# A change to a kernel

A Trainium2 kernel in raw Bass. Each change is traced through the code before it is run; then its result is given, and at the end why.

## The inputs

The reference program's inputs, by name, type and shape:

~~~text
x: float32 [4, 512, 512]
ctx_1024: float32 [4, 512, 256]
L0_attn_w_q: float32 [512, 512]
L0_attn_w_k: float32 [512, 512]
L0_attn_w_v: float32 [512, 512]
L0_attn_w_o: float32 [512, 512]
L0_xattn_in_proj_w: float32 [512, 256]
L0_xattn_conv_w: float32 [512, 4]
L0_xattn_conv_b: float32 [512]
L0_xattn_x_proj_w: float32 [48, 512]
L0_xattn_dt_proj_w: float32 [512, 16]
L0_xattn_dt_proj_b: float32 [512]
L0_xattn_A_log: float32 [512, 16]
L0_xattn_D: float32 [512]
L0_ffn_router_w: float32 [8, 512]
L0_ffn_w_gate: float32 [8, 352, 512]
L0_ffn_w_up: float32 [8, 352, 512]
L0_ffn_w_down: float32 [8, 512, 352]
~~~

## The kernel

This version passes the check below. Parts that the changes do not touch are left out, as marked.

~~~python
from contextlib import ExitStack
import concourse.bass as bass
from concourse import mybir
P = 128
NB, S, E = 4, 512, 512
KT = E // P
TOK = NB * S
TT = TOK // P
TB = S // P
HD, HG = 32, 4
NG = 4
NST = 16
DCX, KC = 256, 2
DC = 4
DR = 16
NBC = 2 * NST
XR = 3 * NBC + DR
TURNS = NB * NG
NE, FI = 8, 352
FK = 3
FL = FI - 2 * P
TILES = (2 * TOK) // P + NE
EPS = 1e-5
ROUND = 1.5 * 2.0**23
# ... lines 25 to 31 stand in the diff
F32 = mybir.dt.float32
BF16 = mybir.dt.bfloat16
I32 = mybir.dt.int32
U32 = mybir.dt.uint32
# ... lines 36 to 45 left out
NDA, NBS, NH, NHC, NPT = 4, 4, 3, 4, 3
class Chain:
    def __init__(self, eng, sem):
        self.eng, self.sem, self.done, self.at, self.n, self.per = eng, sem, 0, 0, 0, None
    def turn(self, i, per):
        self.at, self.n, self.per = i * per + self.done, 0, per
# ... lines 52 to 54 left out
        self.at = self.done
    def mark(self, ins):
        ins.then_inc(self.sem, 1)
# ... lines 58 to 61 left out
    def link(self, ins):
        self.eng.wait_ge(self.sem, self.mark(ins))
def apart(eng, steps):
    eng.sem_inc(steps, 1)
def decoder_layer(nc, x, ctx_t, w_attn_t, in_w_t, ssm_par, xp_t, dt_w_t, router_t, wg_t, wu_t, wd_t,
                  k_square, k_sel, k_shift, k_head, k_route, out):
    x_tok = x.rearrange("b (t p) c -> b p t c", p=P)
    with ExitStack() as ctx:
        base = (nc.sbuf_base + 63) // 64 * 64
        def at(name, offset, shape, dt):
            return nc.alloc_sbuf_tensor_at(name, shape, dt, offset=base + int(offset))
        def psum(name, shape, dt):
            return ctx.enter_context(nc.psum_tensor(name, shape, dt))
        def sem(name):
            return ctx.enter_context(nc.semaphore(name))
# ... lines 77 to 103 left out
        f_junk = at("f_junk", 0, [P, KT, E], F32)
        f_xc = at("f_xc", 8 * KB, [P, TB, E], F32)
        f_xm = at("f_xm", 16 * KB, [P, TB, E], F32)
        f_xq = at("f_xq", 24 * KB, [P, TB, E], BF16)
        f_dg = at("f_dg", 28 * KB, [P, TB, P], F32)
        f_ctx = at("f_ctx", 30 * KB, [P, NB, KC, S], F32)
        f_xp = at("f_xp", 46 * KB, [P, NG, S + DC - 1], F32)
        f_cv = at("f_cv", 55 * KB, [P, 2, S], F32)
        f_r1 = at("f_r1", 134 * KB, [P, S], F32)
        uy = at("uy", 88 * KB, [P, TURNS, S], F32)
        w_stage = at("w_stage", 88 * KB, [P, 4, KT, E], F32)
        bcs = at("bcs", 120 * KB, [3 * NBC, TOK], BF16)
        dt_w = at("dt_w", 124 * KB, [XR, E], F32)
        in_w = at("in_w", 126 * KB, [P, KC, E], F32)
        h = at("h", 126 * KB, [P, NH, S], F32)
        xp_w = at("xp_w", 130 * KB, [P, NG, XR], F32)
        Du = at("Du", 134 * KB, [P, S], F32)
        qz = [at("qz0", 86 * KB, [P, S], F32), at("qz1", 132 * KB, [P, S], F32)]
        zeros = at("zeros", 132 * KB, [P, E], F32)
        j_z = at("j_z", 120 * KB, [P, TB, E], F32)
        j_x = at("j_x", 128 * KB, [P, TB, E], F32)
        wT = at("wT", 136 * KB, [P, 4, KT, E], BF16)
# ... lines 126 to 132 stand in the diff
        identB = take("identB", [P, P], BF16, 256)
        maskQ = take("maskQ", [P, P], BF16, 256)
        maskK = take("maskK", [P, P], BF16, 256)
        triB = take("triB", [P, P], BF16, 256)
# ... lines 137 to 139 left out
        sel = take("sel", [3 * NBC, NBC, P], BF16, 8 * KB)
        shift = take("shift", [P, HG, P], BF16, KB)
        par = take("par", [P, NG, DC + 3 + NST], F32, 384)
        negA = take("negA", [P, NG, NST], F32, 256)
# ... lines 144 to 167 left out
        xd = at("xd", 199 * KB, [XR, TOK], F32)
# ... lines 169 to 218 left out
        slots_x = nc.dram_tensor("slots_x", (TILES * P, E), F32, kind="Internal").ap()
        slots_y = nc.dram_tensor("slots_y", (TILES * P, E), F32, kind="Internal").ap()
        d_const, d_ssm, d_ctx = sem("d_const"), sem("d_ssm"), [sem("d_ctx0"), sem("d_ctx1")]
        d_w = [sem(f"d_w{i}") for i in range(4)]
        d_x = [sem(f"d_x{i}") for i in range(NB)]
# ... lines 224 to 235 stand in the diff
            sem, ("dA_done", "B_ps", "B_ev", "dBu_done", "scan_done", "C_ps", "hC_done", "y_acc",
                  "y_ev", "Du_done"))
        q_ps, q_ev, k_ps, k_ev, v_ps, v_ev, s_ps, max_done, mhl_done, mT_ps, mT_ev = map(
            sem, ("q_ps", "q_ev", "k_ps", "k_ev", "v_ps", "v_ev", "s_ps", "max_done", "mhl_done",
                  "mT_ps", "mT_ev"))
        sum_done = sem("sum_done")
        q16_done, k16_done, qz_done = sem("q16_done"), sem("k16_done"), sem("qz_done")
        st_ps, exp_done, pv_done, o_ev, dtw_ev = map(sem, ("st_ps", "exp_done", "pv_done", "o_ev", "dtw_ev"))
        main_done = sem("main_done")
        d_jx, j_used, j_quant, j_tr, j_trev, j_proj, j_x1, j_stats, j_rstd, j_silu, j_zt, j_gate, j_x2 = map(
            sem, ("d_jx", "j_used", "j_quant", "j_tr", "j_trev", "j_proj", "j_x1", "j_stats", "j_rstd",
                  "j_silu", "j_zt", "j_gate", "j_x2"))
        j_stats2, j_rstd2, j_nm2, j_norm, j_nt, j_ntev, j_lg, j_lgev = map(
            sem, ("j_stats2", "j_rstd2", "j_nm2", "j_norm", "j_nt", "j_ntev", "j_lg", "j_lgev"))
        r_c, r_exp, r_mask, r_rank, r_slots, r_norm = map(
            sem, ("r_c", "r_exp", "r_mask", "r_rank", "r_slots", "r_norm"))
        sc_done = [sem(f"sc_done{i}") for i in range(4)]
        d_wg, d_wu, d_wd = sem("d_wg"), sem("d_wu"), sem("d_wd")
        d_ex = [sem("d_ex0"), sem("d_ex1")]
        d_ey = [sem("d_ey0"), sem("d_ey1")]
        hi_done, w_split, e_hi = sem("hi_done"), sem("w_split"), sem("e_hi")
        e_tr, e_trev, e_g, e_silu, e_act, e_at, e_atev, e_d, e_dev = map(
            sem, ("e_tr", "e_trev", "e_g", "e_silu", "e_act", "e_at", "e_atev", "e_d", "e_dev"))
        vf_ones = sem("vf_ones")
        g_row = [sem(f"g_row{i}") for i in range(4)]
        o_done = sem("o_done")
        d_out = [sem(f"d_out{i}") for i in range(4)]
        block = ctx.enter_context(nc.Block())
        @block.sync
        def _(sp):
            def load_w(w):
                sp.dma_start(w_stage[:, w], w_attn_t[w].rearrange("(k p) o -> p k o", p=P)).then_inc(d_w[w], 16)
            def load_x(b):
                sp.dma_start(xa[:, b * TB:(b + 1) * TB], x_tok[b]).then_inc(d_x[b], 16)
            def load_ctx(b):
                sp.dma_start(f_ctx[:, b], ctx_t[b].rearrange("(k p) l -> p k l", p=P)).then_inc(d_ctx[b > 0], 16)
            load_w(0)
            sp.dma_start(c_sq[:], k_square.rearrange("k p c -> p k c")).then_inc(d_const, 16)
            load_x(0)
            sp.dma_start(c_sel[:], k_sel).then_inc(d_const, 16)
            sp.dma_start(c_shift[:], k_shift).then_inc(d_const, 16)
            sp.dma_start(headm[:], k_head).then_inc(d_const, 16)
            sp.dma_start(par[:], ssm_par.rearrange("(g p) c -> p g c", p=P)).then_inc(d_ssm, 16)
            sp.dma_start(in_w[:], in_w_t.rearrange("(k p) o -> p k o", p=P)).then_inc(d_ssm, 16)
            load_ctx(0)
            sp.dma_start(dt_w[:], dt_w_t).then_inc(d_ssm, 16)
            sp.dma_start(xp_w[:], xp_t.rearrange("(g p) c -> p g c", p=P)).then_inc(d_ssm, 16)
            sp.dma_start(rw[:], router_t.rearrange("(k p) e -> p k e", p=P)).then_inc(d_const, 16)
            for w in range(1, 4):
                load_w(w)
            for b in range(1, NB):
                load_x(b)
                load_ctx(b)
            sp.wait_ge(zeroed, 1)
            sp.dma_start(slots_x.rearrange("(t p) c -> p t c", p=P),
                         zeros[:, None, :].broadcast_to([P, TILES, E])).then_inc(d_zero, 16)
            sp.wait_ge(main_done, 4)
            for b in range(NB):
                sp.wait_ge(j_used, b + 1)
                sp.dma_start(j_x[:], x_tok[b]).then_inc(d_jx, 16)
                w, w_t, done = ((wg, wg_t, d_wg), (wu, wu_t, d_wu))[b // 2]
# ... lines 297 to 303 stand in the diff
            sp.dma_start(wd[0:FL, :, 2], wd_t[:, 2 * P:FI, :].rearrange("e p o -> p e o")).then_inc(d_wd, 16)
            for c in range(4):
                sp.wait_ge(sc_done[c], 8 * TT)
            slots_xt = slots_x.rearrange("(t p) c -> t p c", p=P)
            with sp.Fori(0, TILES // 2) as i:
                for c in range(2):
                    sp.wait_ge(e_tr, i * 2 + c + 1)
                    sp.dma_start(e_x[:, c], slots_xt[i * 2 + c]).then_inc(d_ex[c], 16)
            for c in range(4):
                sp.wait_ge(d_out[c], 16 * (TT // 4))
        @block.gpsimd
        def _(pool):
            own = Chain(pool, pool_own)
            nc.gpsimd.memset(zeros[:], 0.0).then_inc(zeroed, 1)
            nc.gpsimd.memset(onesF[:], 1.0).then_inc(consts, 1)
# ... lines 319 to 327 stand in the diff
                    own.link(nc.gpsimd.tensor_tensor(sp_ab[:], sp_u1[:], sp_one[:, 0:1].broadcast_to([P, S]), ALU.subtract))
                elif part == 1:
                    own.link(nc.gpsimd.tensor_tensor(sp_ex[:], sp_ex[:], sp_ab[:], ALU.subtract))
                elif part == 2:
                    pool.wait_ge(dt_relu, i)
                    own.link(nc.gpsimd.tensor_tensor(sp_ab[:], sp_ex[:], du[:, par_], ALU.add))
                elif part == 3:
                    pool.wait_ge(dt_ln, i)
                    own.link(nc.gpsimd.tensor_tensor(delta[:, par_], delta[:, par_], sp_ab[:], ALU.add))
                    pool.sem_inc(dt_done, 1)
                else:
                    nc.gpsimd.tensor_tensor(du[:, par_], delta[:, par_], uy[:, nx], ALU.mult).then_inc(du_done, 1)
# ... lines 340 to 343 left out
            with pool.Fori(0, TURNS // 2) as pair:
              own.turn(pair, 8)
              for c in range(2):
                it = pair * 2 + c
                pool.wait_ge(du_done, it + 1)
                for n in range(NST):
                    pool.wait_ge(B_ev, it * NST + n + 2)
                    pool.wait_ge(scan_done, it * NST + n + 1)
                    nc.gpsimd.tensor_tensor(dBu[:, n % NDA], du[:, c], Bs[:, n % NBS],
                                            ALU.mult).then_inc(dBu_done, 1)
# ... lines 354 to 356 left out
            pool.wait_ge(du_done, TURNS + 1)
# ... lines 358 to 361 left out
            def rstd_2(b):
                pool.wait_ge(j_stats2, b + 1)
                nc.gpsimd.tensor_tensor(rs2[:, bass.ts(b, TB)], vare[:], halfs[:], ALU.pow).then_inc(j_rstd2, 1)
# ... lines 365 to 371 left out
            for t in range(TT):
                pool.wait_ge(r_norm, t + 1)
                for j in range(2):
                    pool.indirect_dma_start(
                        out=slots_x, out_offset=bass.IndirectOffsetOnAxis(ap=slot[:, j, t:t + 1], axis=0),
# ... lines 377 to 379 left out
            for t in range(TT):
                if t >= 4:
                    pool.wait_ge(o_done, t - 3)
                for j in range(2):
                    pool.indirect_dma_start(
                        out=o_r[:, t % 4, j], out_offset=None, in_=slots_y,
                        in_offset=bass.IndirectOffsetOnAxis(ap=slot[:, j, t:t + 1], axis=0)).then_inc(g_row[t % 4], 16)
        @block.scalar
        def _(act):
            own = Chain(act, act_own)
            for free, count in ((B_ev, 1), (exp_done, 1), (y_ev, 1), (f_trev, 2), (f_rowev, 1), (f_inev, 2),
                                (f_xdev, 1), (f_silu, 2), (j_trev, 2), (j_ntev, 2), (d_ey[0], 16),
# ... lines 392 to 395 left out
                own.link(nc.scalar.activation(f_junk[:], w_stage[:, w], ACT.Abs, accum_out=wstat[:, 0, w:w + 1]))
                act.sem_inc(wabs_done, 1)
            magnitudes(0)
# ... lines 399 to 404 stand in the diff
            def take_xd(b):
                act.wait_ge(f_xd, b + 1)
                nc.scalar.activation(xd[:, bass.ts(b, S)], bank[5][0:XR, :], ACT.Copy).then_inc(f_xdev, 1)
# ... lines 408 to 413 stand in the diff
                                         bias=nmean[:, t:t + 1]).then_inc(f_centred, 1)
                take_in(b, 2)
# ... lines 416 to 428 stand in the diff
                silu_u(b, 3)
            front(0, None)
            for w in range(1, 4):
                magnitudes(w)
            with act.Fori(0, NB - 1) as i:
                front(i + 1, i)
            dtb = DC + 1
            def softplus_mid(g, i, to, part):
                if part == 0:
                    act.wait_ge(dt_ps, i)
                    nc.scalar.activation(du[:, to], ps_misc[:], ACT.Relu, bias=par[:, g, dtb:dtb + 1]).then_inc(dt_relu, 1)
                    nc.scalar.activation(sp_ab[:], ps_misc[:], ACT.Abs, bias=par[:, g, dtb:dtb + 1]).then_inc(dt_abs, 1)
                elif part == 1:
                    act.wait_ge(dt_abs, i)
                    nc.scalar.activation(sp_ex[:], sp_ab[:], ACT.Exp, scale=-1.0).then_inc(dt_exp, 1)
                elif part == 2:
                    act.wait_ge(dt_exp, i)
                    nc.scalar.activation(sp_u1[:], sp_ex[:], ACT.Copy, bias=1.0).then_inc(dt_u1, 1)
# ... lines 447 to 449 left out
            act.wait_ge(f_silu, NB * NG + 2)
            nc.scalar.preload_act_table_set("natural_log_exp_and_others")
            own.link(nc.scalar.activation(negA[:], par[:, :, DC + 3:], ACT.Exp))
            own.link(nc.scalar.activation(negA[:], negA[:], ACT.Copy, scale=-1.0))
            for part in range(4):
# ... lines 455 to 460 stand in the diff
            act.wait_ge(dt_done, 1)
            for n in range(2):
                nc.scalar.activation(dA[:, n], delta[:, 0], ACT.Exp, scale=negA[:, 0, n:n + 1]).then_inc(dA_done, 1)
            with act.Fori(0, TURNS) as it:
                b, g = it // NG, it % NG
                for n in range(NST):
                    act.wait_ge(B_ps, it * NST + n + 2)
                    act.wait_ge(dBu_done, it * NST + n + 2)
                    nc.scalar.activation(Bs[:, (n + 1) % NBS], ps_B[:], ACT.Copy).then_inc(B_ev, 1)
# ... lines 470 to 473 left out
                    nc.scalar.activation(dA[:, (n + 2) % NDA], delta[:, nx % 2], ACT.Exp,
                                         scale=negA[:, nx % NG, (n + 2) % NST:(n + 2) % NST + 1]).then_inc(dA_done, 1)
                    if n == 0:
                        act.wait_ge(y_acc, it * NACC + NHC)
                        nc.scalar.activation(Du[:], uy[:, it], ACT.Identity,
                                             scale=par[:, g, DC + 2:DC + 3]).then_inc(Du_done, 1)
                        act.wait_ge(q_ev, it + 1)
                        apart(act, act_steps)
                        nc.scalar.activation(q16[:], qf[:], ACT.Copy).then_inc(q16_done, 1)
                        act.wait_ge(k_ev, it + 1)
                        apart(act, act_steps)
                        nc.scalar.activation(k16[:], kf[:], ACT.Copy).then_inc(k16_done, 1)
                        act.wait_ge(v_ps, it + 1)
                        for t in range(TB):
                            ins = nc.scalar.activation(vf[:, t, :, 0:HD],
                                                       ps_v[:, t * P:(t + 1) * P].rearrange("p (h d) -> p h d", d=HD),
                                                       ACT.Identity, scale=dqv[:, bass.ds(b * TB + t, 1)])
                        ins.then_inc(v_ev, 1)
                    if n == 1:
                        nc.scalar.activation(dt_wc[:], dt_w[:, bass.ds((it + 1) % NG * P, P)], ACT.Copy).then_inc(dtw_ev, 1)
                    for hh in QZ_STEP.get(n, []):
                        act.wait_ge(st_ps, it * 16 + max(hh - 1, 0) * TB)
                        apart(act, act_steps)
                        nc.scalar.activation(qz[hh % 2][:], qf[:], ACT.Copy, scale=headm[:, hh:hh + 1]).then_inc(qz_done, 1)
                    if n == MT_STEP:
                        act.wait_ge(mT_ps, it + 1)
                        nc.scalar.activation(mT[0:2 * HG], ps_misc.bitcast(BF16)[0:2 * HG, 0:S], ACT.Copy).then_inc(mT_ev, 1)
# ... lines 501 to 510 left out
                nc.scalar.activation(uy[:, it], ps_y[:], ACT.Copy).then_inc(y_ev, 1)
            act.wait_ge(y_ev, TURNS + 1)
            act.sem_inc(main_done, 1)
            def rows_back(b, t):
                act.wait_ge(j_tr, b * TB + t + 1)
                nc.scalar.activation(j_qT[:, :, t * P:(t + 1) * P],
                                     bank[t % 2].bitcast(BF16)[:, 0:E].rearrange("p (k c) -> p k c", k=KT),
                                     ACT.Copy).then_inc(j_trev, 1)
            def gate(b, t):
                nc.scalar.activation(j_z[:, t], xa[:, b * TB + t], ACT.Silu, bias=nmean[:, t:t + 1],
                                     scale=rstd[:, t:t + 1]).then_inc(j_silu, 1)
            def norm(b):
                act.wait_ge(j_nm2, b * 2 + 2)
                def norm_back(t):
                    act.wait_ge(j_nt, b * TB + t + 3)
                    nc.scalar.activation(j_nT[:, t % 2], bank[5 + t % 2][:], ACT.Copy).then_inc(j_ntev, 1)
                for t in range(TB):
                    act.wait_ge(j_nt, b * TB + t + 1)
                    nc.scalar.activation(j_n[:, t % 2], xa[:, b * TB + t], ACT.Identity,
                                         bias=nm2[:, bass.ds(b * TB + t, 1)],
                                         scale=rs2[:, bass.ds(b * TB + t, 1)]).then_inc(j_norm, 1)
# ... lines 532 to 534 left out
            for t in range(TB):
                rows_back(0, t)
            with act.Fori(0, NB - 1) as b:
                act.wait_ge(j_nm2, b * 2 + 1)
# ... lines 539 to 544 stand in the diff
                w = (wg, wu)[c // NE]
                if c % NE == 0:
                    act.wait_ge((d_wg, d_wu)[c // NE], 16 * NE)
                if c >= 2:
                    act.wait_ge(w_split, c - 1)
                nc.scalar.activation(w_hi[:, c % 2], w[:, c % NE], ACT.Copy, scale=W_UP).then_inc(hi_done, 1)
            act.wait_ge(j_nm2, NB * 2 - 1)
            act.wait_ge(j_zt, (NB - 1) * TB + 1)
            for t in range(TB):
                gate(NB - 1, t)
            high_part(0)
            high_part(1)
            norm(NB - 1)
            high_part(2)
# ... lines 559 to 572 stand in the diff
                act.wait_ge(e_g, j + 1)
                nc.scalar.activation(e_xT[:, c, 0], bank[0][:], ACT.Copy).then_inc(e_hi, 1)
            def silu(j, c):
                act.wait_ge(e_g, j + 3)
                act.wait_ge(e_act, j + 1)
                nc.scalar.activation(e_s[:, c], bank[1 + c][:, 0:FI], ACT.Silu, scale=1 / W_UP).then_inc(e_silu, 1)
# ... lines 579 to 584 left out
            with act.Fori(0, TILES // 2 - 1) as i:
# ... lines 586 to 597 left out
        def _(pe):
# ... lines 599 to 607 left out
            def project_in(b, g):
                pe.wait_ge(f_inev, b * NG + g + 1)
# ... lines 610 to 613 left out
            def project_xd(b):
                pe.wait_ge(f_silu, b * NG + NG + 2)
                pe.wait_ge(f_xdev, b + 1)
                for g in range(NG):
                    last = mm(bank[5][0:XR, :], xp_w[:, g], uy[:, b * NG + g], start=g == 0, stop=g == NG - 1)
                last.then_inc(f_xd, 1)
            def front(b, before):
                project_in(b, 0)
                project_in(b, 1)
                if before is not None:
                    project_xd(before)
                project_in(b, 2)
                project_in(b, 3)
                for t in range(TB):
                    pe.wait_ge(f_quant, b * TB + t + 1)
                    pe.wait_ge(f_trev, b * TB + t + 1)
                    for k in range(KT):
                        last = nc.tensor.transpose(bank[t % 2].bitcast(BF16)[:, k * P:(k + 1) * P],
                                                   f_xq[:, t, k * P:(k + 1) * P], identB[:])
                    last.then_inc(f_tr, 1)
                pe.wait_ge(f_diag, b + 1)
                pe.wait_ge(f_rowev, b + 1)
                mm(bank[2][:], onesF[:], f_dg[:].rearrange("p t c -> p (t c)"), start=True, stop=True).then_inc(f_row, 1)
            front(0, None)
            pe.wait_ge(wabs_done, 4)
            mm(bank[7][:, 0:3], onesF[:], wstat[:, 0, 1:], start=True, stop=True).then_inc(wsum_done, 1)
            pe.wait_ge(d_ctx[1], 16 * (NB - 1))
            with pe.Fori(0, NB - 1) as i:
                front(i + 1, i)
# ... lines 643 to 654 stand in the diff
                    else:
                        pe.wait_ge(hC_done, it * NST + n + 3)
                    if n == 0:
# ... lines 658 to 662 left out
                def scores(m):
# ... lines 664 to 674 left out
                    r = slice(hh * HD, (hh + 1) * HD)
# ... lines 676 to 703 left out
                for n in range(NST):
                    pe.wait_ge(B_ev, it * NST + n + 2)
                    b_n = b if n < NST - 1 else (it + 1) % TURNS // NG
                    mm(ps_B[:], sel[:, (n + 1) % NST], bcs[:, bass.ds(b_n * S, S)], start=True, stop=True).then_inc(B_ps, 1)
                    pe.wait_ge(hC_done, it * NST + n + 1)
                    mm(ps_C[n % 2][:], sel[:, NST + n], bcs[:, bass.ds(b * S, S)], start=True, stop=True).then_inc(C_ps, 1)
# ... lines 710 to 747 left out
                    if n == 3:
                        pe.wait_ge(q_ev, it + 1)
                        pe.wait_ge(dtw_ev, it + 1)
                        mm(ps_misc[:], dt_wc[:], xd[:, bass.ds((it + 1) % TURNS // NG * S, S)],
# ... lines 752 to 755 left out
            pe.wait_ge(y_acc, TURNS * NACC + NHC)
            pe.sem_inc(main_done, 1)
            def rows_t(b):
                for t in range(TB):
                    pe.wait_ge(j_quant, b * TB + t + 1)
# ... lines 761 to 765 left out
            def project(b):
                for t in range(TB):
                    pe.wait_ge(j_trev, b * TB + t + 3)
                    pe.wait_ge(j_x1, b * TB + t + 1)
                    for k in range(KT):
# ... lines 771 to 778 stand in the diff
                        last = nc.tensor.transpose(ps_z[t % 3][:, k * P:(k + 1) * P], j_z[:, t, k * P:(k + 1) * P],
                                                   identF[:])
                    last.then_inc(j_zt, 1)
            def route(b):
# ... lines 783 to 788 left out
                for t in range(TB):
# ... lines 790 to 795 left out
                    if t == 1:
                        pe.wait_ge(j_lgev, b + 1)
                    if t >= 1:
                        logits(t - 1)
                logits(TB - 1).then_inc(j_lg, 1)
# ... lines 801 to 811 stand in the diff
            mm(bank[1][:, 0:TT * NE], onesB[:], ohB[:].rearrange("p t e -> p (t e)"),
               start=True, stop=True).then_inc(r_rank, 1)
            pe.wait_ge(r_slots, 1)
            def expert(j):
                return pe.value_load(tile_e[0:1, bass.ds(j, 1)], min_val=0, max_val=NE - 1)
# ... lines 817 to 848 left out
            pe.wait_ge(w_split, CHUNKS)
# ... lines 850 to 865 left out
        def _(dve):
# ... lines 867 to 879 left out
            v.tensor_copy(sel[:], c_sel[:, :, None].broadcast_to([3 * NBC, NBC, P])).then_inc(consts, 1)
            def ternary(ws, sums, w_0):
# ... lines 882 to 884 left out
                for w in range(w_0, w_0 + ws):
                    own.link(v.tensor_scalar(w_stage[:, w], w_stage[:, w], wstat[:, 2, w:w + 1], 1.0, ALU.mult, ALU.min))
                    own.link(v.tensor_scalar(w_stage[:, w], w_stage[:, w], -1.0, ROUND, ALU.max, ALU.add))
                    v.tensor_scalar(wT[:, w], w_stage[:, w], ROUND, None, ALU.subtract).then_inc(wt_done, 1)
            def stats_x(b):
# ... lines 890 to 892 left out
                apart(dve, dve_steps)
# ... lines 894 to 896 left out
                own.mark(v.tensor_scalar(nmean[:], mv[:, :, 0], -1.0, None, ALU.mult))
                v.tensor_scalar(vare[:], mv[:, :, 1], EPS, None, ALU.add).then_inc(f_stats, 1)
            def quantise_x(b):
# ... lines 900 to 902 left out
                own.link(v.tensor_tensor(clip[:], amax[:], rstd[:], ALU.mult))
                own.link(v.tensor_scalar(clip[:], clip[:], 1e-5, None, ALU.max))
                own.mark(v.tensor_scalar(dq[:, bass.ts(b, TB)], clip[:], 1.0 / 127, None, ALU.mult))
                own.link(v.reciprocal(tmp4[:], clip[:]))
                own.link(v.scalar_tensor_tensor(out=qs[:], in0=tmp4[:], scalar=127.0, in1=rstd[:], op0=ALU.mult, op1=ALU.mult))
                for t in range(TB):
                    own.link(v.tensor_scalar(f_xm[:, t], f_xc[:, t], qs[:, t:t + 1], ROUND, ALU.mult, ALU.add))
                    v.tensor_scalar(f_xq[:, t], f_xm[:, t], ROUND, 127.0, ALU.subtract, ALU.min).then_inc(f_quant, 1)
                for t in range(TB):
# ... lines 912 to 921 stand in the diff
                    if j < DC - 1:
                        own.link(ins)
                ins.then_inc(f_conv, 1)
            def split_bc(b):
                dve.wait_ge(f_xdev, b + 2)
                apart(dve, dve_steps)
                cols = bass.ts(b, S)
                own.link(v.tensor_copy(bcs[:, cols], xd[0:3 * NBC, cols]))
                own.link(v.tensor_tensor(f_r1[0:3 * NBC], xd[0:3 * NBC, cols], bcs[:, cols], ALU.subtract))
                apart(dve, dve_steps)
                own.mark(v.tensor_copy(bcs[NBC:2 * NBC, cols], f_r1[NBC:2 * NBC]))
                own.link(v.tensor_copy(bcs[2 * NBC:, cols], f_r1[2 * NBC:3 * NBC]))
# ... lines 934 to 953 stand in the diff
            dve.wait_ge(wt_done, 4)
            for b in range(1, NB):
# ... lines 956 to 966 stand in the diff
                own.turn(it, 1 + HG)
                b, g = it // NG, it % NG
                def times_C(n):
                    dve.wait_ge(scan_done, it * NST + n + 1 + NDA)
                    dve.wait_ge(C_ps, it * NST + n + 1)
                    before = n - NHC + (NST if n < NHC else 0)
                    if SUM_FIRST - 1 <= before < SUM_LAST:
                        if n < NHC:
                            dve.wait_ge(sum_done, it * NSUM)
                        else:
                            dve.wait_ge(sum_done, it * NSUM + before - SUM_FIRST + 2)
                    elif n < NHC:
                        dve.wait_ge(y_acc, it * NACC + NHC - (NST - 1 - before))
                    else:
                        dve.wait_ge(y_acc, it * NACC + NHC + before + 1)
                    v.tensor_tensor(hC[:, n % NHC], h[:, n % NH], ps_C[n % 2][:], ALU.mult).then_inc(hC_done, 1)
                def add_before(n):
# ... lines 984 to 986 left out
                    v.tensor_tensor(hC[:, n % NHC], hC[:, n % NHC], hC[:, (n - 1) % NHC], ALU.add).then_inc(sum_done, 1)
                def head_out(hh):
# ... lines 989 to 991 left out
                    v.tensor_tensor(xa[:, bass.ts(b, TB), bass.ds(g * P + hh * HD, HD)], po[:, :, 0:HD],
                                    rden[:, hh, :, None].broadcast_to([P, TB, HD]), ALU.mult).then_inc(o_ev, 1)
                for n in range(NST):
# ... lines 995 to 997 left out
                    v.tensor_tensor_scan(h[:, n % NH], dA[:, n % NDA], dBu[:, n % NDA], 0.0,
                                         ALU.mult, ALU.add).then_inc(scan_done, 1)
# ... lines 1000 to 1003 left out
                    if n == 0:
                        dve.wait_ge(q_ps, it + 1)
                        v.scalar_tensor_tensor(out=qf[:], in0=ps_misc[:], scalar=cqk[:, 0:1],
                                               in1=scale_row[:, bass.ts(b, S)], op0=ALU.mult, op1=ALU.mult).then_inc(q_ev, 1)
                        dve.wait_ge(k_ps, it + 1)
                        v.tensor_tensor(kf[:], ps_k[:], scale_row[:, bass.ts(b, S)], ALU.mult).then_inc(k_ev, 1)
# ... lines 1010 to 1013 left out
                    if n == 6:
                        dve.wait_ge(max_done, it * 16 + 16)
                        own.link(v.tensor_copy(mhl[:, :, 0:HG], mx[:]))
                        v.tensor_tensor(mhl[:, :, HG:], mx[:], mhl[:, :, 0:HG], ALU.subtract).then_inc(mhl_done, 1)
# ... lines 1018 to 1022 left out
            own.ended(TURNS)
            dve.wait_ge(o_ev, TURNS * HG + 1)
            dve.sem_inc(main_done, 1)
            def stats(b, done):
                apart(dve, dve_steps)
# ... lines 1028 to 1030 left out
                apart(dve, dve_steps)
# ... lines 1032 to 1034 left out
                v.tensor_scalar(vare[:], mv[:, :, 1], EPS, None, ALU.add).then_inc(done, 1)
            def quantise(b):
                own.link(v.tensor_reduce(amax[:], xa[:, bass.ts(b, TB)], AX, ALU.max, apply_absolute_value=True))
                own.link(v.tensor_scalar(clip[:], amax[:], 1e-5, None, ALU.max))
                own.link(v.reciprocal(qs[:], clip[:]))
                own.mark(v.tensor_scalar(tmp4[:], clip[:], 1.0 / 127, wstat[:, 1, 3:4], ALU.mult, ALU.mult))
                own.link(v.tensor_scalar(qs[:], qs[:], 127.0, None, ALU.mult))
# ... lines 1042 to 1061 stand in the diff
                    dve.wait_ge(j_gate, b * TB + t + 2)
# ... lines 1063 to 1069 stand in the diff
                dve.wait_ge(j_lg, b + 1)
                apart(dve, dve_steps)
                v.tensor_copy(lg[:, bass.ts(b, TB)], bank[7][:, 0:TB * NE].rearrange("p (t e) -> p t e", e=NE)).then_inc(j_lgev, 1)
            def split_weights(c):
                w, w16 = ((wg, wg16), (wu, wu16))[c // NE]
                dve.wait_ge(hi_done, c + 1)
                own.link(v.scalar_tensor_tensor(out=w16[:, c % NE, :, :, 1], in0=w[:, c % NE], scalar=W_UP, in1=w_hi[:, c % 2],
# ... lines 1077 to 1091 stand in the diff
            def over_e(a):
                return a[:, :, None].broadcast_to([P, TT, NE])
            dve.wait_ge(j_lgev, NB + 1)
            dve.wait_ge(d_route, 16)
            own.link(v.tensor_reduce(m16[:], lg[:], AX, ALU.max))
            v.tensor_tensor(pr[:], lg[:], over_e(m16), ALU.subtract).then_inc(r_c, 1)
            split_weights(2)
            split_weights(3)
            dve.wait_ge(r_exp, 1)
            own.link(v.tensor_reduce(z16[:], pr[:], AX, ALU.add))
            own.link(v.reciprocal(m16[:], z16[:]))
            own.link(v.tensor_tensor(pr[:], pr[:], over_e(m16), ALU.mult))
# ... lines 1104 to 1109 left out
            own.link(v.tensor_tensor(z16[:], top8[:, :, 0], top8[:, :, 1], ALU.add))
            own.link(v.tensor_scalar(z16[:], z16[:], 1e-20, None, ALU.add))
            own.link(v.reciprocal(m16[:], z16[:]))
            for j in range(2):
                own.mark(v.tensor_tensor(w12[:, j], top8[:, :, j], m16[:], ALU.mult))
# ... lines 1115 to 1120 stand in the diff
                                          cnt[:].rearrange("p e t -> p (e t)"), 0.0, ALU.mult, ALU.add))
            own.mark(v.tensor_tensor(cnt[:], incl[:], cnt[:], ALU.subtract))
            own.mark(v.memset(ones8[:], 1.0))
            own.link(v.tensor_scalar(nt[:, 0], incl[:, :, TT - 1], 1.0 / P, 127.0 / 256, ALU.mult, ALU.add))
            own.link(v.tensor_scalar(nt[:, 1], nt[:, 0], ROUND, None, ALU.add))
            own.link(v.tensor_scalar(nt[:, 0], nt[:, 1], ROUND, None, ALU.subtract))
            own.link(v.tensor_tensor_scan(nt[:, 2], ones8[:], nt[:, 0], 0.0, ALU.mult, ALU.add))
            own.link(v.tensor_tensor(nt[:, 3], nt[:, 2], nt[:, 0], ALU.subtract))
            own.link(v.tensor_scalar(nt[:, 3], nt[:, 3], float(P), None, ALU.mult))
            own.link(v.tensor_tensor(smat[:], bank[0][:, 0:TT * NE].rearrange("p (t e) -> p t e", e=NE),
                                     cnt[:].rearrange("p e t -> p t e"), ALU.add))
            own.link(v.tensor_tensor(smat[:], smat[:], nt[:, 3:4].broadcast_to([P, TT, NE]), ALU.add))
            for j in range(2):
                own.link(v.tensor_tensor(sx[:], smat[:], oh[:, j], ALU.mult))
                own.link(v.tensor_reduce(slf[:, j], sx[:], AX, ALU.add))
            own.mark(v.tensor_copy(slot[:], slf[:]))
# ... lines 1137 to 1143 stand in the diff
                v.tensor_tensor(e_xT[:, c, 1], bank[0][:], e_xT[:, c, 0], ALU.subtract).then_inc(e_trev, 1)
            def act(j, c):
                dve.wait_ge(e_silu, j + 1)
                dve.wait_ge(e_at, j + 1)
                v.scalar_tensor_tensor(out=e_a[:, c], in0=bank[3 + c][:, 0:FI], scalar=1 / W_UP, in1=e_s[:, c],
                                       op0=ALU.mult, op1=ALU.mult).then_inc(e_act, 1)
# ... lines 1150 to 1163 left out
            with dve.Fori(0, TILES // 2 - 1) as i:
# ... lines 1165 to 1175 left out
            for t in range(TT):
# ... lines 1177 to 1181 left out
                v.scalar_tensor_tensor(out=o_o[:, t % 4], in0=o_r[:, t % 4, 1], scalar=w12[:, 1, t:t + 1],
                                       in1=o_o[:, t % 4], op0=ALU.mult, op1=ALU.add).then_inc(o_done, 1)
# ... lines 1184 to 1226 left out
~~~

## The check

Each version is built for the chip and then run in the instruction-level simulator with its race detector on. The run must end, and the outputs must be finite and agree with the reference within bounds. A version can fail by a data race, a semaphore race, a deadlock, NaN or inf, wrong values, a read of memory that it has not written, or a refusal by the build. The simulator fills memory that was never written with NaN and refuses most reads of bytes that still belong to an earlier tile.

## Change 1, to the kernel above

~~~diff
--- before.py
+++ after.py
@@ -25,7 +25,7 @@
 KB = 1024
 W_UP = 16.0
 CHUNKS = 2 * NE
-FRONT_DVE, JOIN_DVE = 36, 29
+FRONT_DVE, JOIN_DVE = 27, 29
 ALU = mybir.AluOpType
 ACT = mybir.ActivationFunctionType
 AX = mybir.AxisListType.X
@@ -126,7 +126,7 @@
         j_q = at("j_q", 136 * KB, [P, TB, E], BF16)
         j_qT = at("j_qT", 140 * KB, [P, KT, S], BF16)
         j_m = at("j_m", 144 * KB, [P, 2, E], F32)
-        j_g = at("j_g", 136 * KB, [P, E], F32)
+        j_g = at("j_g", 144 * KB, [P, E], F32)
         xa = at("xa", 152 * KB, [P, TT, E], F32)
         o = 184 * KB
         identF = take("identF", [P, P], F32, 512)
@@ -224,12 +224,13 @@
         d_zero, d_route = sem("d_zero"), sem("d_route")
         consts, zeroed = sem("consts"), sem("zeroed")
         wabs_done, wsum_done, wt_done = sem("wabs_done"), sem("wsum_done"), sem("wt_done")
-        dve_steps, act_steps, pe_steps = sem("dve_steps"), sem("act_steps"), sem("pe_steps")
+        dve_steps, act_steps, pool_steps = sem("dve_steps"), sem("act_steps"), sem("pool_steps")
         dve_own, act_own, pool_own = sem("dve_own"), sem("act_own"), sem("pool_own")
         f_stats, f_rstd, f_centred, f_quant, f_tr, f_trev, f_diag, f_row, f_rowev = map(
             sem, ("f_stats", "f_rstd", "f_centred", "f_quant", "f_tr", "f_trev", "f_diag", "f_row", "f_rowev"))
         f_in, f_inev, f_conv, f_silu, f_xd, f_xdev, f_split = map(
             sem, ("f_in", "f_inev", "f_conv", "f_silu", "f_xd", "f_xdev", "f_split"))
+        f_tap, bc_1, bc_2, rest_1, rest_2 = map(sem, ("f_tap", "bc_1", "bc_2", "rest_1", "rest_2"))
         dt_ps, dt_abs, dt_exp, dt_u1, dt_ln, dt_relu, dt_done, du_done = map(
             sem, ("dt_ps", "dt_abs", "dt_exp", "dt_u1", "dt_ln", "dt_relu", "dt_done", "du_done"))
         dA_done, B_ps, B_ev, dBu_done, scan_done, C_ps, hC_done, y_acc, y_ev, Du_done = map(
@@ -297,7 +298,7 @@
                 half = slice(b % 2 * NE // 2, (b % 2 + 1) * NE // 2)
                 for e in range(half.start, half.stop):
                     sp.dma_start(w[:, e], w_t[e].rearrange("(k p) i -> p k i", p=P)).then_inc(done, 16)
-            sp.wait_ge(j_lgev, NB + 1)
+            sp.wait_ge(j_nm2, 2 * NB)
             sp.dma_start(c_route[:], k_route).then_inc(d_route, 16)
             for c in range(2):
                 sp.dma_start(wd[:, :, c], wd_t[:, c * P:(c + 1) * P, :].rearrange("e p o -> p e o")).then_inc(d_wd, 16)
@@ -319,9 +320,22 @@
             nc.gpsimd.memset(onesB[:], 1.0).then_inc(consts, 1)
             own.link(nc.gpsimd.memset(halfs[:], -0.5))
             pool.sem_inc(dBu_done, NBS)
-            with pool.Fori(0, NB) as b:
+            def deviation(b):
                 pool.wait_ge(f_stats, b + 1)
                 nc.gpsimd.tensor_tensor(rstd[:], vare[:], halfs[:], ALU.pow).then_inc(f_rstd, 1)
+            deviation(0)
+            with pool.Fori(0, NB - 1) as i:
+                deviation(i + 1)
+                cols = bass.ts(i, S)
+                pool.wait_ge(bc_1, i + 1)
+                pool.wait_ge(f_split, i)
+                apart(pool, pool_steps)
+                nc.gpsimd.tensor_tensor(f_r1[0:3 * NBC], xd[0:3 * NBC, cols], bcs[:, cols], ALU.subtract).then_inc(rest_1, 1)
+                pool.wait_ge(bc_2, i + 1)
+                apart(pool, pool_steps)
+                nc.gpsimd.tensor_tensor(f_r1[2 * NBC:3 * NBC], f_r1[2 * NBC:3 * NBC], bcs[2 * NBC:, cols],
+                                        ALU.subtract).then_inc(rest_2, 1)
+                pool.wait_ge(rest_2, i + 1)
             def softplus_end(nx, par_, i, part):
                 if part == 0:
                     pool.wait_ge(dt_u1, i)
@@ -399,6 +413,25 @@
             def take_in(b, g):
                 act.wait_ge(f_in, b * NG + g + 1)
                 nc.scalar.activation(f_xp[:, g, DC - 1:], bank[3 + g % 2][:], ACT.Copy).then_inc(f_inev, 1)
+            def first_tap(b, g):
+                act.wait_ge(f_inev, b * NG + g + 3)
+                act.wait_ge(f_silu, b * NG + g + 1)
+                nc.scalar.activation(f_cv[:, g % 2], f_xp[:, g, 0:S], ACT.Identity, bias=par[:, g, DC:DC + 1],
+                                     scale=par[:, g, 0:1]).then_inc(f_tap, 1)
+            def bc_first(b):
+                act.wait_ge(f_xdev, b + 2)
+                apart(act, act_steps)
+                nc.scalar.activation(bcs[:, bass.ts(b, S)], xd[0:3 * NBC, bass.ts(b, S)], ACT.Copy).then_inc(bc_1, 1)
+            def bc_second(b):
+                act.wait_ge(rest_1, b + 1)
+                apart(act, act_steps)
+                for rows in (slice(NBC, 2 * NBC), slice(2 * NBC, 3 * NBC)):
+                    ins = nc.scalar.activation(bcs[rows, bass.ts(b, S)], f_r1[rows], ACT.Copy)
+                ins.then_inc(bc_2, 1)
+            def bc_third(b):
+                act.wait_ge(rest_2, b + 1)
+                apart(act, act_steps)
+                nc.scalar.activation(bcs[2 * NBC:, bass.ts(b, S)], f_r1[2 * NBC:3 * NBC], ACT.Copy).then_inc(f_split, 1)
             def silu_u(b, g):
                 act.wait_ge(f_conv, b * NG + g + 1)
                 nc.scalar.activation(uy[:, b * NG + g], f_cv[:, g % 2], ACT.Silu).then_inc(f_silu, 1)
@@ -408,6 +441,8 @@
             def front(b, before):
                 take_in(b, 0)
                 take_in(b, 1)
+                first_tap(b, 0)
+                first_tap(b, 1)
                 act.wait_ge(f_stats, b + 1)
                 for t in range(TB):
                     nc.scalar.activation(f_xc[:, t], xa[:, b * TB + t], ACT.Identity,
@@ -416,13 +451,20 @@
                 take_in(b, 3)
                 if before is not None:
                     take_xd(before)
+                    bc_first(before)
                 silu_u(b, 0)
+                first_tap(b, 2)
                 silu_u(b, 1)
+                first_tap(b, 3)
+                if before is not None:
+                    bc_second(before)
                 for t in range(TB):
                     act.wait_ge(f_tr, b * TB + t + 1)
                     nc.scalar.activation(xqT[:, :, bass.ds(b * S + t * P, P)],
                                          bank[t % 2].bitcast(BF16)[:, 0:E].rearrange("p (k c) -> p k c", k=KT),
                                          ACT.Copy).then_inc(f_trev, 1)
+                if before is not None:
+                    bc_third(before)
                 act.wait_ge(f_row, b + 1)
                 nc.scalar.activation(scale_row[:, bass.ts(b, S)], bank[2][:], ACT.Copy).then_inc(f_rowev, 1)
                 silu_u(b, 2)
@@ -455,6 +497,7 @@
                 softplus_mid(0, 1, 0, part)
             take_xd(NB - 1)
             act.wait_ge(d_zero, 16)
+            act.wait_ge(f_split, NB)
             act.wait_ge(vf_ones, 1)
             act.wait_ge(B_ps, 1)
             nc.scalar.activation(Bs[:, 0], ps_B[:], ACT.Copy).then_inc(B_ev, 1)
@@ -539,6 +582,7 @@
                 act.wait_ge(j_zt, b * TB + 1)
                 for t in range(TB):
                     gate(b, t)
+                for t in range(TB):
                     rows_back(b + 1, t)
                 norm(b)
             def high_part(c):
@@ -559,14 +603,16 @@
             high_part(3)
             act.wait_ge(r_c, 1)
             nc.scalar.activation(pr[:], pr[:], ACT.Exp).then_inc(r_exp, 1)
+            high_part(4)
+            high_part(5)
             act.wait_ge(r_slots, 1)
             for t in range(TT):
                 if t >= 4:
                     act.wait_ge(sc_done[t % 4], 32 * (t // 4))
                 nc.scalar.activation(j_n4[:, t % 4], xa[:, t], ACT.Identity, bias=nm2[:, t:t + 1],
                                      scale=rs2[:, t:t + 1]).then_inc(r_norm, 1)
-                if t + 4 < CHUNKS:
-                    high_part(t + 4)
+                if t + 6 < CHUNKS:
+                    high_part(t + 6)
             slots_yt = slots_y.rearrange("(t p) c -> t p c", p=P)
             def transposed(j, c):
                 act.wait_ge(e_tr, j + 3)
@@ -643,12 +689,14 @@
             pe.wait_ge(f_trev, TT + 2)
             mm(ps_misc[:], dt_w[:, 0:P], xd[:, 0:S], start=True, stop=True).then_inc(dt_ps, 1)
             project_xd(NB - 1)
-            pe.wait_ge(f_split, NB)
+            pe.wait_ge(f_xdev, NB + 1)
+            pe.wait_ge(f_split, 1)
             pe.wait_ge(wt_done, 4)
             pe.wait_ge(vf_ones, 1)
             mm(ps_B[:], sel[:, 0], bcs[:, 0:S], start=True, stop=True).then_inc(B_ps, 1)
             with pe.Fori(0, TURNS) as it:
                 b, g = it // NG, it % NG
+                pe.wait_ge(f_split, (it + 1) % TURNS // NG + 1)
                 def accumulate(n):
                     if n == SUM_LAST:
                         pe.wait_ge(sum_done, it * NSUM + NSUM)
@@ -771,8 +819,8 @@
                         last = mm(bank[2 + t % 2][:], j_qT[:, k, t * P:(t + 1) * P], wT[:, 3, k],
                                   start=k == 0, stop=k == KT - 1)
                     last.then_inc(j_proj, 1)
-            def gate_t(b):
-                for t in range(TB):
+            def gate_t(b, tiles):
+                for t in tiles:
                     pe.wait_ge(j_silu, b * TB + t + 1)
                     pe.wait_ge(j_gate, b * TB + (t - 1 if t == 3 else 1))
                     for k in range(KT):
@@ -801,11 +849,12 @@
             rows_t(0)
             project(0)
             with pe.Fori(0, NB - 1) as b:
+                gate_t(b, range(TB - 1))
                 rows_t(b + 1)
-                gate_t(b)
+                gate_t(b, [TB - 1])
                 project(b + 1)
                 route(b)
-            gate_t(NB - 1)
+            gate_t(NB - 1, range(TB))
             route(NB - 1)
             pe.wait_ge(r_mask, 1)
             mm(bank[0][:, 0:TT * NE], triB[:], ohB[:].rearrange("p t e -> p (t e)"), start=True, stop=True)
@@ -912,10 +961,7 @@
                     last = v.tensor_scalar(f_dg[:, t], identF[:], dq[:, bass.ds(b * TB + t, 1)], None, ALU.mult)
                 last.then_inc(f_diag, 1)
             def convolve(b, g):
-                dve.wait_ge(f_inev, b * NG + g + 3)
-                dve.wait_ge(f_silu, b * NG + g + 1)
-                own.link(v.tensor_scalar(f_cv[:, g % 2], f_xp[:, g, 0:S], par[:, g, 0:1], par[:, g, DC:DC + 1],
-                                         ALU.mult, ALU.add))
+                dve.wait_ge(f_tap, b * NG + g + 1)
                 for j in range(1, DC):
                     ins = v.scalar_tensor_tensor(out=f_cv[:, g % 2], in0=f_xp[:, g, j:j + S], scalar=par[:, g, j:j + 1],
                                                  in1=f_cv[:, g % 2], op0=ALU.mult, op1=ALU.add)
@@ -934,20 +980,18 @@
                 own.link(v.tensor_tensor(f_r1[2 * NBC:3 * NBC], f_r1[2 * NBC:3 * NBC], bcs[2 * NBC:, cols], ALU.subtract))
                 apart(dve, dve_steps)
                 v.tensor_copy(bcs[2 * NBC:, cols], f_r1[2 * NBC:3 * NBC]).then_inc(f_split, 1)
-            def front(b, before):
+            def front(b):
                 stats_x(b)
                 convolve(b, 0)
                 convolve(b, 1)
                 quantise_x(b)
-                if before is not None:
-                    split_bc(before)
                 convolve(b, 2)
                 convolve(b, 3)
             dve.wait_ge(wsum_done, 1)
             ternary(1, bank[6][:, 0:1], 0)
             dve.wait_ge(wt_done, 1)
             dve.wait_ge(d_x[0], 16)
-            front(0, None)
+            front(0)
             dve.wait_ge(wsum_done, 2)
             ternary(3, bank[7][:, 0:3], 1)
             own.link(v.tensor_scalar(cqk[:, 0:1], wstat[:, 1, 0:1], wstat[:, 1, 1:2], HD ** -0.5, ALU.mult, ALU.mult))
@@ -956,11 +1000,10 @@
                 dve.wait_ge(d_x[b], 16)
             with dve.Fori(0, NB - 1) as i:
                 own.turn(i, FRONT_DVE)
-                front(i + 1, i)
+                front(i + 1)
             own.ended(NB - 1)
             own.link(v.tensor_scalar(dqv[:], dq[:], wstat[:, 1, 2:3], None, ALU.mult))
             split_bc(NB - 1)
-            dve.wait_ge(f_split, NB)
             v.memset(mT[:], 0.0)
             v.memset(vf[:, :, :, HD:], 1.0).then_inc(vf_ones, 1)
             with dve.Fori(0, TURNS) as it:
@@ -1042,20 +1085,26 @@
                 for t in range(TB):
                     own.link(v.tensor_scalar(j_m[:, t % 2], xa[:, b * TB + t], qs[:, t:t + 1], ROUND, ALU.mult, ALU.add))
                     v.tensor_scalar(j_q[:, t], j_m[:, t % 2], ROUND, 127.0, ALU.subtract, ALU.min).then_inc(j_quant, 1)
-            def residual(b):
-                dve.wait_ge(d_jx, b * 16 + 16)
-                for t in range(TB):
+            def residual(b, tiles):
+                if 0 in tiles:
+                    dve.wait_ge(d_jx, b * 16 + 16)
+                for t in tiles:
                     dve.wait_ge(j_proj, b * TB + t + 1)
                     v.scalar_tensor_tensor(out=xa[:, b * TB + t], in0=bank[2 + t % 2][:], scalar=tmp4[:, t:t + 1],
                                            in1=j_x[:, t], op0=ALU.mult, op1=ALU.add).then_inc(j_x1, 1)
+            def residual_stats(b):
                 dve.wait_ge(j_x1, b * TB + TB + 2)
                 dve.sem_inc(j_used, 1)
                 stats(b, j_stats)
+            def gate_mean(b):
                 dve.wait_ge(j_rstd, b + 1)
+                apart(dve, dve_steps)
                 v.scalar_tensor_tensor(out=nmean[:], in0=mv[:, :, 0], scalar=-1.0, in1=rstd[:], op0=ALU.mult,
                                        op1=ALU.mult).then_inc(j_nm2, 1)
-            def gated(b):
+            def gated(b, quantised):
+                dve.wait_ge(j_quant, quantised * TB)
                 dve.wait_ge(j_silu, b * TB + TB)
+                apart(dve, dve_steps)
                 for t in range(TB):
                     dve.wait_ge(j_zt, b * TB + t + 2)
                     v.tensor_tensor(j_g[:], ps_z[t % 3][:], uy[:, b * TB + t], ALU.mult).then_inc(j_gate, 1)
@@ -1063,7 +1112,9 @@
                     part = xa[:, bass.ts(b, TB), t * P:(t + 1) * P]
                     own.link(v.tensor_tensor(part, part, j_g[:].rearrange("p (t c) -> p t c", t=TB), ALU.add))
                 stats(b, j_stats2)
+            def router_mean(b):
                 dve.wait_ge(j_rstd2, b + 1)
+                apart(dve, dve_steps)
                 v.scalar_tensor_tensor(out=nm2[:, bass.ts(b, TB)], in0=mv[:, :, 0], scalar=-1.0,
                                        in1=rs2[:, bass.ts(b, TB)], op0=ALU.mult, op1=ALU.mult).then_inc(j_nm2, 1)
             def take_logits(b):
@@ -1077,15 +1128,22 @@
                                                 op0=ALU.mult, op1=ALU.subtract))
                 v.tensor_copy(w16[:, c % NE, :, :, 0], w_hi[:, c % 2]).then_inc(w_split, 1)
             quantise(0)
-            residual(0)
+            residual(0, range(TB))
+            residual_stats(0)
+            gate_mean(0)
             with dve.Fori(0, NB - 1) as b:
                 own.turn(b, JOIN_DVE)
                 quantise(b + 1)
-                gated(b)
-                residual(b + 1)
+                gated(b, b + 2)
+                residual(b + 1, range(2))
+                router_mean(b)
+                residual(b + 1, range(2, TB))
+                residual_stats(b + 1)
                 take_logits(b)
+                gate_mean(b + 1)
             own.ended(NB - 1)
-            gated(NB - 1)
+            gated(NB - 1, NB)
+            router_mean(NB - 1)
             split_weights(0)
             split_weights(1)
             take_logits(NB - 1)
@@ -1115,6 +1173,7 @@
                 own.link(v.tensor_copy(ixf[:, j], ix8[:, :, j]))
                 own.link(v.tensor_tensor(oh[:, j], iota_e, over_e(ixf[:, j]), ALU.is_equal))
             v.tensor_tensor(ohB[:], oh[:, 0], oh[:, 1], ALU.add).then_inc(r_mask, 1)
+            split_weights(4)
             dve.wait_ge(r_rank, 1)
             own.link(v.tensor_copy(cnt[:], bank[1][:, 0:TT * NE].rearrange("p (t e) -> p e t", e=NE)))
             own.link(v.tensor_tensor_scan(incl[:].rearrange("p e t -> p (e t)"), c_route[:, TT * NE:2 * TT * NE],
@@ -1137,7 +1196,7 @@
             own.link(v.tensor_tensor(cmp[:], tile_no, nt[:, 2:3].broadcast_to([P, TILES, NE]), ALU.is_ge))
             own.link(v.tensor_reduce(tef[:], cmp[:], AX, ALU.add))
             v.tensor_scalar(tile_e[:], tef[:], float(NE - 1), None, ALU.min).then_inc(r_slots, 1)
-            for c in range(4, CHUNKS):
+            for c in range(5, CHUNKS):
                 split_weights(c)
             def low_part(j, c):
                 dve.wait_ge(e_hi, j + 1)
~~~

### Trace

1. The hunks in order.
- `FRONT_DVE` 36 to 27.
- `j_g` 136 KB to 144 KB.
- `pe_steps` replaced by `pool_steps`; new semaphores `f_tap`, `bc_1`, `bc_2`, `rest_1`, `rest_2`.
- SP loads `c_route` and `wd` after `j_nm2` reaches 8, not after `j_lgev`.
- Pool does the two subtractions of the bf16 split for batches 0 to 2 (`f_r1`, `xd`, `bcs`).
- ACT gets `first_tap` (`f_cv`, `f_xp`, `par`) and `bc_first/second/third`, plus a wait on `f_split`.
- ACT runs all gates before `rows_back`; `high_part(4)` and `(5)` move up.
- PE waits on `f_xdev`, then on `f_split` per turn; `gate_t` is split around `rows_t`.
- DVE drops the first tap and the looped `split_bc`, drops one `f_split` wait, reorders the join, moves `split_weights(4)` up.

2. `FRONT_DVE`. Each `convolve` loses one `own.link`: 4 per trip. `split_bc` has link, link, mark, link, link: 5. 36 - 9 = 27, which agrees. `JOIN_DVE`: reordering adds only `apart`, which increments `dve_steps` and not the chain, and a wait on `j_quant`. The count stays 29.

3. First tap. `first_tap(b, g)` waits `f_inev` for b*4+g+3. With the two free counts, that is its own `take_in(b, g)`. `f_silu` b*4+g+1, also with two free, asks that the SiLU two groups back has read slot g%2. At b=0, g=0 the free counts pass it. At b=1, g=2 it needs f_silu 7, meaning 5 SiLUs, and `silu_u(1, 0)` stands just before it. At b=3, g=3 it needs 16, meaning 14, and `silu_u(3, 1)` is the fourteenth. No self-deadlock. `convolve` waits `f_tap` b*4+g+1, with no free count, so its in-place read of `f_cv` sees the tap.

4. Does ACT see `par` and the zero columns of `f_xp`? ACT reaches the tap only after `f_in`, which PE raises after its projection. PE needs `in_w`, on the same `d_ssm` as `par`. The exact waits and the clearing of `f_xp` are in left-out lines, so this rests on the transitive order and cannot be read fully. Overwriting `f_xp[:, g]` in the next batch follows `silu_u(b, g)`, which waited `f_conv`, so both readers are finished.

5. Split, i=0. ACT: `take_xd(0)`, wait f_xdev 2 (one free), `bc_first` writes bcs, bc_1=1. Pool: bc_1>=1, f_split>=0, writes `f_r1`, rest_1=1. ACT `bc_second` writes rows 32:64 and 64:96 from `f_r1`, bc_2=1. Pool subtracts rows 64:96 in place, rest_2=1. ACT `bc_third` writes rows 64:96, f_split=1. Pool at i=1 waits f_split>=1 before rewriting `f_r1`. At i=2 it is f_split>=2. Every hand-over has a wait, and starts 0, 32 and 64 are shared by input and output. `bc_second` increments only on its second copy; the Trainium skill's PSUM page says the ScalarE queue is strict FIFO. All operands are SBUF, which Pool may touch.

6. Can this cycle? Pool runs `deviation(i+1)` first, needing f_stats from DVE `stats_x(i+1)`, which needs nothing from the split. ACT waits rest_1 only after `bc_first`, two SiLUs and two taps. DVE convolutions need only taps, and `quantise_x` needs f_rstd from the deviation. PE `project_xd` needs SiLUs of the former batch. No cycle.

7. Last batch: is `f_split` raised by two engines in an undefined order? ACT raises 1 to 3 and DVE raises 4. DVE's `split_bc(3)` waits `f_xdev` 5, raised by `take_xd(3)`, which follows `bc_third(2)` on ACT. So the fourth comes after the third, and `f_r1` and `bcs` are free of ACT and Pool. It closes.

8. `Du` shares 134 KB with `f_r1`. ACT writes `Du` only after the added `act.wait_ge(f_split, NB)`. PE reads `bcs`: at it=0 it waits f_split>=1, at it=3 f_split>=2 for the prefetch of batch 1, at it=11 f_split>=4, at it=15 f_split>=1, and `b`=3 was covered at it=11. bank[5] is covered by `f_xdev` 5. The removed DVE wait covered only `split_bc` before memsets of `mT` and `vf`; their addresses are left out, but the other engines' front accesses precede `f_xdev` 5.

9. `j_g` now overlaps slot 0 of `j_m` (144 to 146 KB) and leaves `wT[:, 3]` at 148 KB alone. `gated(b, b+2)` waits j_quant (b+2)*4: 8, 12, 16 in the loop. That means every quantise read of `j_m` has completed. The next quantise follows linked adds, so `j_g` has been read. Since `j_g` no longer lies over `j_q`, PE may do gates before `rows_t(b+1)`.

10. Join order. PE `gate_t(b, 0..2)` needs j_silu from ACT, whose gates need j_nm2 2b+1 and j_zt b*4+1, both from before. `rows_t(b+1)` needs `quantise(b+1)`, first in the DVE trip. Gate tile 3 needs j_gate b*4+2, which is the first product with one free count; `gated` needs only quantise, four SiLUs and transposes 0 onward. ACT then runs `rows_back`, PE runs `project(b+1)`, and DVE `residual(b+1)` follows. `route(b)` needs `router_mean(b)`, which stands between the two residual parts. Project tile 3 needs the residual of tile 1, which precedes `router_mean`. No cycle.

11. Does a delayed mean read clobbered `mv` or `vare`? Between `stats(b, j_stats2)` and `router_mean` only `xa` is written. `residual_stats(b+1)` comes after `router_mean` has waited `j_rstd2`. `gate_mean(b+1)` comes before the next `stats`. nmean and rstd change only after DVE waited all of `j_silu`. `j_nm2` counts 1, then 2b+2 and 2b+3, up to 8: ACT's waits match.

12. Weight chunks. `high_part(4)` needs w_split 3 and `(5)` needs 4; splits 2 and 3 run before DVE waits r_exp. `split_weights(4)` needs hi_done 5, raised after Exp without waiting r_slots. t=0 runs `high_part(6)`, needing w_split 5, which precedes r_slots. t=9 runs chunk 15, so all 16 are covered.

13. SP at j_nm2=8. `uy`, `j_z` and `j_x` are consumed by then: DVE waited j_zt and all products, and the residuals ended. Still live are `j_n`, `j_nT`, `rw` and the logits of batch 3. The addresses of `c_route`, `wd` and `j_n` are left out, so an overlap cannot be shown. Any use of `pe_steps` in left-out lines is likewise not visible; no printed line uses it.

14. Weighing. No printed line yields a fault. The riskiest new access is `f_r1` shared by Pool, ACT and DVE, closed by `pool.wait_ge(f_split, i)` and the `f_xdev` wait in `split_bc`. What remains is the early SP load over unseen addresses, a possible race. The forecast is that the version passes.

Verdict before the run: it passes the check (chance of passing: 82 in 100).

### Result

The version passed the check.

## Why change 1 passed

A near version failed with a data race:

~~~text
RaceCondition: Serialization hazard (Pool instruction with Q7 core 0 reading SBUF partitions 64-79 then Pool instruction with Q7 core 4 reading SBUF partitions 64-79): the earlier instruction is Pool instruction #13 and engine Pool is only synchronized with Pool instructions through #12 when the current instruction issues; two Q7 cores both reading, or both writing, the same 16 SBUF partitions at the same time can corrupt data and hang the Pool engine (seen on trn2 hardware). Make the Pool engine wait for the earlier instruction's completion before it issues the current one.
Earlier instruction:
[cut]
~~~

From that version to this one:

~~~diff
--- before.py
+++ after.py
@@ -336,4 +336,5 @@
                 nc.gpsimd.tensor_tensor(f_r1[2 * NBC:3 * NBC], f_r1[2 * NBC:3 * NBC], bcs[2 * NBC:, cols],
                                         ALU.subtract).then_inc(rest_2, 1)
+                pool.wait_ge(rest_2, i + 1)
             def softplus_end(nx, par_, i, part):
                 if part == 0:
~~~

The easiest place to break is the Pool loop of the new split. Its last subtraction works on `f_r1[2 * NBC:3 * NBC]`, which starts at partition 64 (NBC = 32). Q7 cores are counted from the operand's start partition, so core 0 handles 64 to 79 there. The next Pool instruction, `deviation(i + 1)` of the following trip, raises `vare` to a power over 128 partitions from 0, so core 4 handles 64 to 79. The Trainium skill's GPSIMD page says consecutive Pool instructions are no barrier between the cores; the message adds that two cores both reading, or both writing, the same 16 partitions is a hazard.

The line `pool.wait_ge(rest_2, i + 1)` holds Pool until that subtraction has completed. The near version differs only by lacking it. Its message, core 0 then core 4 reading 64 to 79, fits this pair; which tensors #13 and its successor use is likely, not named. `pool.wait_ge(f_stats, b + 1)` does not help, since statistics do not depend on `rest_2`, and `pool.wait_ge(f_split, i)` comes after the deviation.

Inside a trip, `bc_2` follows `rest_1` through ACT, so the first subtraction, which starts at 0, completes before the one at 64.

On a chip. No chip run of this version is shown, and a pass in the simulator leaves that open.

The trace in hindsight. Step 5 came closest: it traced rest_1, bc_2, rest_2 and f_split and noted the starts 0, 32 and 64, but compared them only within one instruction, not between neighbouring Pool instructions. Step 14 named `pool.wait_ge(f_split, i)` as a closing line, beside the `f_xdev` wait in `split_bc`; that guards the reuse of `f_r1` but not the power in `deviation(i + 1)`, which issues before it. The added wait on `rest_2` went unmentioned, so the forecast rests on sound reasons that miss the sharpest risk.

Steps 4, 8 and 13 leaned on left-out lines: the loading of `par`, the place of `mT` and `vf`, and the early `c_route` and `wd` loads. The pass settles these for the check, as it does the `pe_steps` doubt.

To carry over. When work moved to Pool includes an operand that starts at a partition other than 0, check that Pool waits for its completion, or drains, before the next Pool instruction that, from another start, reads partitions it read or writes partitions it wrote, including across the loop's back edge.
